# A change to a kernel

A Trainium2 kernel in Tile. Each change is traced through the code before it is run; then its result is given, and at the end why.

## The inputs

From the reference program:

~~~python
kernel_name = 'mk_decoder_postln_d4_seqx_r8_d4c26f'
~~~

The reference program's inputs, by name, type and shape:

~~~text
x: float32 [64, 64, 256]
ctx_2048: float32 [64, 64, 256]
mask_1xSxS2_ff0: float32 [1, 64, 64]
L0_attn_q_w: float32 [256, 256]
L0_attn_q_b: float32 [256]
L0_attn_k_w: float32 [16, 256]
L0_attn_k_b: float32 [16]
L0_attn_v_w: float32 [16, 256]
L0_attn_v_b: float32 [16]
L0_attn_o_w: float32 [256, 256]
L0_attn_o_b: float32 [256]
L0_ffn_wq_gate: int32 [704, 256]
L0_ffn_s_gate: float32 [704]
L0_ffn_wq_up: int32 [704, 256]
L0_ffn_s_up: float32 [704]
L0_ffn_wq_down: int32 [256, 704]
L0_ffn_s_down: float32 [256]
L1_attn_Wq: float32 [256, 2048]
L1_attn_bq: float32 [2048]
L1_attn_Wk: float32 [256, 128]
L1_attn_bk: float32 [128]
L1_attn_Wv: float32 [256, 128]
L1_attn_bv: float32 [128]
L1_attn_Wo: float32 [2048, 256]
L1_attn_bo: float32 [256]
L1_xattn_gamma: float32 []
L1_ffn_W_g: float32 [1024, 256]
L1_ffn_W_u: float32 [1024, 256]
L1_ffn_W_d: float32 [256, 1024]
L2_attn_w_qkv: float32 [768, 256]
L2_attn_w_swiglu: float32 [2048, 256]
L2_attn_w_out: float32 [256, 1024]
L2_xattn_w: float32 [256]
L2_xattn_u: float32 [256]
L2_ffn_weight: bfloat16 [256, 256]
L2_ffn_bias: bfloat16 [256]
L3_attn_Wq: float32 [256, 2048]
L3_attn_Wk: float32 [256, 2048]
L3_attn_Wv: float32 [256, 2048]
L3_attn_Wproj: float32 [2048, 256]
L3_attn_q_rms_w: float32 [128]
L3_attn_k_rms_w: float32 [128]
L3_attn_subln_w: float32 [128]
L3_xattn_Wq: float32 [256, 2048]
L3_xattn_bq: float32 [2048]
L3_xattn_Wk: float32 [256, 512]
L3_xattn_bk: float32 [512]
L3_xattn_Wv: float32 [256, 512]
L3_xattn_bv: float32 [512]
L3_xattn_Wo: float32 [2048, 256]
L3_xattn_qn_w: float32 [128]
L3_xattn_kn_w: float32 [128]
L3_ffn_w_fc: float32 [1024, 256]
L3_ffn_w_proj: float32 [256, 1024]
~~~

## The kernel

This version passes the check below. Parts that the changes do not touch are left out, as marked.

~~~python
import math
from contextlib import ExitStack
from types import SimpleNamespace
import concourse.bass as bass
import concourse.tile as tile
from concourse import bass_isa, mybir
from concourse.masks import make_identity
from concourse._compat import with_exitstack
F32 = mybir.dt.float32
BF16 = mybir.dt.bfloat16
FP8 = mybir.dt.float8e4
I32 = mybir.dt.int32
# ... lines 13 to 16 left out
P = 128
D = 256
S = 64
TG = 4
NTOK = TG * P
# ... lines 22 to 26 left out
class Linear:
    def __init__(self, dec, shared):
        self.dec, self.nc, nc = dec, dec.nc, dec.nc
# ... lines 30 to 32 left out
        self.bias = new([D], BF16, "l2_fb")
# ... lines 34 to 38 left out
        nc.vector.tensor_scalar(self.wq, w, rws, None, ALU.mult, saturate=False)
        self.cols = dec.small(dec.n_groups, "xmax", bufs=1)
    def all_max(self, col, tag):
        nc, dec = self.nc, self.dec
# ... lines 43 to 51 left out
    def scales(self):
        nc, dec = self.nc, self.dec
        col = dec.small(1, "xmax1", bufs=1)
        nc.vector.tensor_reduce(col, self.cols, AX.X, ALU.max)
        xs, self.rxs = self.all_max(col, "x")
        self.sc = dec.small(1, "xsws", bufs=1)
        nc.vector.tensor_tensor(self.sc, xs, self.ws, ALU.mult)
    def parts(self, g, pool, bank):
        nc, dec = self.nc, self.dec
        x, st = dec.X[g], {}
        def turn():
            st["ps"] = [dec.transpose4([x[:, t, c * P : (c + 1) * P] for t in range(TG)], "xt") for c in range(2)]
        def quantized():
            st["xq"] = pool.tile([P, 2, NTOK], FP8, tag="xq8", name="xq8", bufs=1)
            for c in range(2):
                nc.vector.tensor_scalar(st["xq"][:, c, :], st["ps"][c], self.rxs, None, ALU.mult, saturate=False)
        def tiles(t0):
            ps = bank("o8").rearrange("p (t d) -> p t d", t=2)
            for i in range(2):
                at = (t0 + i) * P
                for c in range(2):
                    nc.tensor.matmul(
                        ps[:, i, :], st["xq"][:, c, at : at + P], self.wq[:, c, :], start=c == 0, stop=c == 1
                    )
            y = pool.tile([P, 2, D], BF16, tag="y8", name="y8", bufs=1)
            nc.scalar.activation(y, ps, AF.Copy, scale=self.sc)
            nc.vector.tensor_tensor(y, y, self.bias.unsqueeze(1).broadcast_to([P, 2, D]), ALU.add)
            nc.vector.tensor_tensor(x[:, t0 : t0 + 2, :], y, x[:, t0 : t0 + 2, :], ALU.add)
        ends = dec.normalized_parts(x, x)
        return [turn, quantized, lambda: tiles(0), lambda: tiles(2), *ends]
    def first(self, pool, bank, fill):
# ... lines 83 to 89 stand in the diff
        mv = dec.smallp.tile([P, TG, 2], F32, tag="bnmv", name="bnmv", bufs=4)
        rstd, nb = dec.small(TG, "rstd", bufs=4), dec.small(TG, "nmr", bufs=4)
        def product(t):
            cols = slice(t * P, (t + 1) * P)
            for c in range(2):
# ... lines 95 to 101 left out
            nc.scalar.activation(y[:, t, :], self.banks[:, t % 2, :], AF.Copy, scale=self.sc)
        def rows(t):
            st = dec.smallp.tile([P, 6], F32, tag="bnst1", name="bnst1", bufs=4)
            r, b = rstd[:, t : t + 1], nb[:, t : t + 1]
            nc.vector.tensor_tensor(y[:, t, :], y[:, t, :], self.bias, ALU.add)
            nc.vector.tensor_tensor(x[:, t, :], y[:, t, :], x[:, t, :], ALU.add)
            nc.vector.bn_stats(st, x[:, t, :])
            nc.vector.bn_aggr(mv[:, t, :], st)
            dec.rsqrt(r, mv[:, t, 1:2], 1.0, 1e-5)
            nc.vector.scalar_tensor_tensor(b, mv[:, t, 0:1], -1.0, r, ALU.mult, ALU.mult)
# ... lines 112 to 124 stand in the diff
                self.dram[g, t, i] = dec.tc.dram_tile([P, 512], F32, name=f"l3x_kv{i}_{g}_{t}")
        self.units = list(self.dram)
        self.tiles = set(tiles)
    def load(self):
        self.w = self.dec.keys_values_weight("l3x_wkv0")
    def fill(self, n, pool, tag, bufs, banks, copy):
        dec = self.dec
        while n and self.units:
            n -= 1
            g, t, i = self.units.pop(0)
            ps = dec.bank("kv", bufs=banks)
            for c in range(2):
                dec.nc.tensor.matmul(
                    ps, dec.CT[g][:, c, t * P : (t + 1) * P], self.w[:, i, c, :], start=c == 0, stop=c == 1
                )
            out = pool.tile([P, 512], F32, tag=tag, name="kv", bufs=bufs)
            copy(out, ps)
            dec.nc.scalar.dma_start(out=self.dram[g, t, i], in_=out)
class L1Ffn:
    EPS = 1e-8
    def __init__(self, dec, shared):
        self.dec, self.nc, self.shared, self.state = dec, dec.nc, shared, {}
        self.ident = shared.tile([P, P], BF16, tag="ident", name="ident")
        self.nc.vector.tensor_copy(self.ident, dec.ident)
    def load(self):
        dec, names = self.dec, ("l1_wg", "l1_wu", "l1_wd")
# ... lines 151 to 154 left out
        for w, out, name in zip(self.raw, self.out, names):
            n = dec.ins[name].shape[1]
            dec.load(w.rearrange("p (c n) -> p c n", n=n), dec.ins[name].rearrange("(c p) n -> p c n", p=P))
            self.signs.append(out.rearrange("p (c n) -> p c n", n=n))
# ... lines 159 to 170 left out
    def quantize(self, g, pool=None):
        nc, dec, pool = self.nc, self.dec, pool or self.shared
# ... lines 173 to 176 left out
        st = {}
# ... lines 178 to 198 left out
    def turn(self, g, banks, row_banks, pool=None):
        nc, dec, pool = self.nc, self.dec, pool or self.shared
        xq, am = self.state[g]
        flat = lambda ps: ps if len(ps.shape) == 2 else ps.rearrange("p i n -> p (i n)")
        ps = flat(banks).bitcast(BF16).rearrange("p (c n) -> p c n", c=2)
        for c in range(2):
            for t in range(TG):
                nc.tensor.transpose(ps[:, c, t * P : (t + 1) * P], xq[:, t, c * P : (c + 1) * P], self.ident)
        xt = pool.tile([P, 2, NTOK], BF16, tag="xt", name="xt")
        nc.scalar.copy(xt, ps)
        ps = flat(row_banks)
        for t in range(TG):
            nc.tensor.matmul(
                ps[:, t * P : (t + 1) * P], am[:, t : t + 1].broadcast_to([P, P]), dec.ident, start=True, stop=True
            )
        rows = pool.tile([P, NTOK], F32, tag="rows", name="rows")
        nc.scalar.copy(rows, ps)
        self.state[g] = xt, rows, am
class Decoder:
# ... lines 218 to 220 left out
        self.n_groups = ins["x"].shape[0] // NTOK
        self.turn = 0
    def pool(self, ctx, name, bufs=2, **kw):
        return ctx.enter_context(self.tc.tile_pool(name=name, bufs=bufs, **kw))
    def copy(self, out, in_):
        self.turn ^= 1
        if self.turn:
            self.nc.scalar.copy(out, in_)
        else:
            self.nc.vector.tensor_copy(out, in_)
    def bank(self, name, tag="mm", bufs=4):
        return self.psum.tile([P, 512], F32, tag=tag, name=name, bufs=bufs)
    def small(self, n, tag, bufs=6):
        return self.smallp.tile([P, n], F32, tag=tag, name=tag, bufs=bufs)
    def rsqrt(self, out, in_, scale, eps):
        nc = self.nc
        nc.vector.tensor_scalar(out, in_, scale, eps, ALU.mult, ALU.add)
        n = out.shape[-1]
        nc.gpsimd.tensor_tensor(out, out, self.neg_half[:, :n], ALU.pow)
    def transpose4(self, in_blocks, name):
        ps = self.bank(name, tag="tr", bufs=2)
        for j, blk in enumerate(in_blocks):
            self.nc.tensor.transpose(ps[:, j * P : (j + 1) * P], blk, self.ident)
        return ps
    def transposed(self, src, pool, tag, bufs=None):
        xt = pool.tile([P, 2, NTOK], F32, tag=tag, name=tag, bufs=bufs)
        for c in range(2):
            ps = self.transpose4([src[:, t, c * P : (c + 1) * P] for t in range(TG)], tag)
            self.copy(xt[:, c, :], ps)
        return xt
    def mean_rstd(self, src, n_tiles, eps):
# ... lines 252 to 254 left out
        st = self.smallp.tile([P, n_tiles, 6 * parts], F32, tag="bnst", name="bnst", bufs=4)
        mv = self.smallp.tile([P, n_tiles, 2], F32, tag="bnmv", name="bnmv", bufs=4)
        for t in range(n_tiles):
            for i in range(parts):
                nc.vector.bn_stats(
                    st[:, t, 6 * i : 6 * i + 6], src[:, t, i * 512 : min(n, (i + 1) * 512)]
                )
            nc.vector.bn_aggr(mv[:, t, :], st[:, t, :])
        rstd = self.small(n_tiles, "rstd", bufs=4)
        self.rsqrt(rstd, mv[:, :, 1], 1.0, eps)
        return mv, rstd
    def layernorm(self, out, z, eps=1e-5):
        mv, rstd = self.mean_rstd(z, TG, eps)
        for t in range(TG):
# ... lines 269 to 274 stand in the diff
    def normalized_parts(self, out, z):
        nc, st = self.nc, {}
        def statistics():
            mv, rstd = self.mean_rstd(z, TG, 1e-5)
            st["mv"], st["rstd"] = mv, rstd
        def apply():
            nb = self.small(TG, "nmr", bufs=4)
            rstd = st["rstd"]
            nc.vector.scalar_tensor_tensor(nb, st["mv"][:, :, 0], -1.0, rstd, ALU.mult, ALU.mult)
            for t in range(TG):
                nc.scalar.activation(
                    out[:, t, :], z[:, t, :], AF.Identity, bias=nb[:, t : t + 1], scale=rstd[:, t : t + 1]
                )
        return [statistics, apply]
    def softmax_rows(self, p, scores, n, scale, sums):
        nc = self.nc
        nb = self.small(n, "nb", bufs=8)
        nc.vector.tensor_reduce(nb, scores, AX.X, ALU.max, negate=True)
        if scale != 1.0:
            nc.vector.tensor_scalar_mul(nb, nb, scale)
        for i in range(n):
            nc.scalar.activation(
# ... lines 297 to 299 left out
                bias=nb[:, i : i + 1],
                scale=scale,
                accum_out=sums[:, i : i + 1],
            )
    def pipeline(self, items, stages):
        state = {}
        for step in range(len(items) + len(stages) - 1):
            for s in reversed(range(len(stages))):
                i = step - s
                if 0 <= i < len(items):
                    state[i] = stages[s](*items[i], state.get(i))
                    if s == len(stages) - 1:
                        del state[i]
# ... lines 313 to 328 left out
    def add_row(self, ps, row, start=False, stop=True):
        self.nc.tensor.matmul(ps, self.ones_row, row, start=start, stop=stop)
    def run(self, layers):
        tc, nc, ctx = self.tc, self.nc, self.ctx
        self.const = self.pool(ctx, "const", 1)
        self.smallp = self.pool(ctx, "small", 4)
        self.xpool = self.pool(ctx, "xpool", 1)
        self.ring = self.pool(ctx, "ring", 8)
        self.X, self.CT, self.cns, self.l3_rows = [], [], [], []
        for g in range(self.n_groups):
            self.X.append(self.xpool.tile([P, TG, D], F32, tag=f"x{g}", name=f"x{g}"))
            self.CT.append(self.xpool.tile([P, 2, NTOK], F32, tag=f"ct{g}", name=f"ct{g}"))
# ... lines 341 to 345 left out
        steps = [
# ... lines 347 to 360 left out
    def load_context(self, g):
        rows = slice(g * NTOK, (g + 1) * NTOK)
# ... lines 363 to 367 left out
    def constants(self):
# ... lines 369 to 403 left out
        for r in range(4):
            rows = self.in8[r * 32 : (r + 1) * 32, :]
            keep(rows, [[-8, 4]], 0, 1, 0.0)
            keep(rows, [[8, 4]], 7, -1, 0.0)
    def tile_sum(self, state, g, t, z, a, b):
        nc = self.nc
        if t == 0:
            state[g, "mv"] = self.smallp.tile([P, TG, 2], F32, tag="bnmv", name="bnmv", bufs=4)
        st = self.smallp.tile([P, 6], F32, tag="bnst1", name="bnst1", bufs=4)
# ... lines 413 to 415 left out
    def group_end(self, state, g, x, z, parts=1):
        nc, mv = self.nc, state.pop((g, "mv"))
        rstd, nb = self.small(TG, "rstd", bufs=4), self.small(TG, "nmr", bufs=4)
        self.rsqrt(rstd, mv[:, :, 1], 1.0, 1e-5)
        def apply(ts):
            if ts[0] == 0:
                nc.vector.scalar_tensor_tensor(nb, mv[:, :, 0], -1.0, rstd, ALU.mult, ALU.mult)
            for i in ts:
                nc.scalar.activation(
                    x[:, i, :], z[:, i, :], AF.Identity, bias=nb[:, i : i + 1], scale=rstd[:, i : i + 1]
                )
        n = TG // parts
        return [lambda i=i: apply(range(i * n, i * n + n)) for i in range(parts)]
    def channel_attention(self, state, p_tile, vt_tile, z_tile, s_banks, o_bank):
        nc = self.nc
        half = lambda b: slice(b * S, (b + 1) * S)
        scale = 1.0 / 16.0
# ... lines 433 to 485 left out
    def l0_attn(self, ctx):
# ... lines 487 to 489 left out
        wk = ctx.enter_context(self.tc.tile_pool(name="l0a", bufs=2, reuse_waits="tile"))
# ... lines 491 to 499 left out
        half = lambda b: slice(b * S, (b + 1) * S)
        rows = lambda r: slice(32 * r, 32 * r + 32)
        wide = lambda a: a.unsqueeze(2).broadcast_to([P, 16, S])
        groups, state = {}, {}
        def prepare(g):
            xt = wk.tile([P, 2, NTOK], F32, tag="xt", name="xt", bufs=1)
            qT = wk.tile([P, 2, NTOK], F32, tag="qT", name="qT")
# ... lines 507 to 511 left out
            def turn():
                for c in range(2):
                    ps = self.transpose4([self.X[g][:, t, c * P : (c + 1) * P] for t in range(TG)], "xt")
                    nc.scalar.copy(xt[:, c, :], ps)
# ... lines 516 to 520 left out
            def keys_values():
# ... lines 522 to 528 left out
                vs = wk.tile([P, TG, 16], F32, tag="vs", name="vs")
# ... lines 530 to 540 left out
            def queries(h):
                if h == 0:
                    nc.gpsimd.tensor_tensor(xb, self.X[g], ob.unsqueeze(1).broadcast_to([P, TG, D]), ALU.add)
                else:
                    v, vs = groups.pop((g, "v"))
# ... lines 546 to 553 left out
        def scores(g, t):
            qT, kbd = groups[g][:2]
# ... lines 556 to 582 left out
        def turned(s):
            pts = []
            for h in range(2):
# ... lines 586 to 588 left out
                pt = wk.tile([P, 4, P], F32, tag="pt", name="pt", bufs=4)
# ... lines 590 to 616 left out
        tiles = [(g, t) for g in range(self.n_groups) for t in range(TG)]
# ... lines 618 to 622 left out
            lambda: wk.tile([P, 4, P], F32, tag="pt", name="pt", bufs=4)[:, :2].rearrange("p b (e s) -> p b e s", e=2),
# ... lines 624 to 637 left out
                    ended(*tiles[i - 4], state.pop((i - 4, "ps")))
# ... lines 639 to 661 left out
                    state[i - 3, "ps"] = output(*tiles[i - 3], state.pop((i - 3, "o")))
# ... lines 663 to 672 left out
        wk = ctx.enter_context(self.tc.tile_pool(name="l0b", bufs=2, reuse_waits="tile"))
# ... lines 674 to 696 left out
        state, ends = {}, []
# ... lines 698 to 705 left out
        def turn(g):
            xt = wk.tile([P, 2, NTOK], F32, tag="xt", name="xt")
            for c in range(2):
                ps = self.bank("xt", tag="gu", bufs=3)
                for t in range(TG):
                    nc.tensor.transpose(ps[:, t * P : (t + 1) * P], self.X[g][:, t, c * P : (c + 1) * P], self.ident)
                nc.vector.tensor_copy(xt[:, c, :], ps)
            state[g, "xt"] = xt
# ... lines 714 to 728 left out
                    self.psum.tile([P, 2, D], F32, tag="acc", name="acc", bufs=2) for _ in range(2)
# ... lines 730 to 787 left out
        wo, half, raw = self.l1w[2:]
# ... lines 789 to 798 left out
        nc, xt = self.nc, self.l1_xt[:, g % 2]
        for c, copy in enumerate((nc.vector.tensor_copy, nc.scalar.copy)):
# ... lines 801 to 807 left out
        wk = ctx.enter_context(self.tc.tile_pool(name="l1a", bufs=2, reuse_waits="tile"))
# ... lines 809 to 812 left out
        state, ends = {}, []
# ... lines 814 to 846 left out
            pt = wk.tile([P, TG, P], F32, tag="pt", name="pt")
# ... lines 848 to 866 left out
                    pss.append(self.psum.tile([P, 2, D], F32, tag="acc", name="o", bufs=2))
# ... lines 868 to 872 left out
                state[g, "mv"] = self.smallp.tile([P, TG, 2], F32, tag="bnmv", name="bnmv", bufs=4)
            for i in range(2):
                t = 2 * half + i
                st = self.smallp.tile([P, 6], F32, tag="bnst1", name="bnst1", bufs=4)
# ... lines 877 to 915 left out
    def l1_xattn(self, ctx, shared, later, first):
        nc, ins = self.nc, self.ins
        wk = self.pool(ctx, "l1x", 2)
        bank = lambda name: self.psum.tile([P, 2, D], F32, tag="b", name=name, bufs=8)
        gamma = self.spread(self.const, "l1_gamma", 1)
        scale = 1.0 / math.sqrt(8.0)
        NB = 4
# ... lines 923 to 942 left out
        state = {}
# ... lines 944 to 956 left out
        def scored(new, old, j, half):
# ... lines 958 to 966 left out
            for n in range(2):
# ... lines 968 to 971 left out
                for k, ps in enumerate(sks):
                    x_, c_, rows = xr[old % NB], cr[old % NB], group(rb + k)
# ... lines 974 to 1045 left out
        def normalized(g):
            z = state.pop((g, "z"))
            mv, rstd = self.mean_rstd(z, TG, 1e-5)
# ... lines 1049 to 1052 left out
        tiles = [(g, t) for g in range(self.n_groups) for t in range(TG)]
# ... lines 1054 to 1057 left out
        before, turn, wait, units = None, None, 0, 0
        first.load()
        ahead = first.weights() + first.quantize(0) + [lambda: first.turn(0, bank("xt"), bank("rows"))]
        with self.tc.manual_schedule(engines=engines):
            for step in range(n + 2):
# ... lines 1063 to 1081 left out
                turn = new
# ... lines 1083 to 1085 left out
    def quantized_rows(self, out, src, n_tiles, n, eps, work, levels):
        nc = self.nc
        mv, rstd = self.mean_rstd(src, n_tiles, eps)
# ... lines 1089 to 1093 left out
        nc.vector.tensor_reduce(am, work, AX.X, ALU.max, apply_absolute_value=True)
# ... lines 1095 to 1097 left out
        for t in range(n_tiles):
            w, st, rt = work[:, t, :], s[:, t : t + 1], am[:, t : t + 1]
# ... lines 1100 to 1106 left out
    def l1_ffn(self, ctx, shared, later, first):
        nc = self.nc
        HC = 8
        wk = ctx.enter_context(self.tc.tile_pool(name="l1f", bufs=2, reuse_waits="tile"))
        wg, wu, wd = first.signs
        state = first.state
        def hidden(g, i):
            xt, rows, _ = state[g]
# ... lines 1115 to 1127 left out
                    self.psum.tile([P, 2, D], F32, tag="acc", name="acc", bufs=2) for _ in range(2)
# ... lines 1129 to 1172 left out
    def l2_mix(self, ctx, linear):
        nc, ins = self.nc, self.ins
        EPS, HC, NB = 1.1920929e-07, 8, NTOK // S
        wk = self.pool(ctx, "l2m", 2)
# ... lines 1177 to 1189 left out
        fill = lambda n: context.fill(n, wk, "hid", 4, 3, nc.scalar.copy)
# ... lines 1191 to 1195 left out
        state = {}
# ... lines 1197 to 1215 left out
            xt = wk.tile([P, 2, NTOK], F32, tag="xt", name="xt")
# ... lines 1217 to 1268 left out
        def down(g, i):
# ... lines 1270 to 1272 left out
                    self.psum.tile([P, 2, D], F32, tag="acc", name="acc", bufs=2) for _ in range(2)
# ... lines 1274 to 1281 left out
            x, acc = self.X[g], state.pop((g, "acc"))
# ... lines 1283 to 1288 left out
        def recurrence(g):
# ... lines 1290 to 1300 left out
                pq = wk.tile([P, 2, NTOK], F32, tag="xt" if own else "pq", name="pq", bufs=2 if own else 1)
# ... lines 1302 to 1356 left out
            steps = [part for parts in zip(*halves) for half in parts for part in half]
            return steps, finish
        def mixing(g):
            def two(t):
                qkv(g, t)
                mixed(g, t - 1)
            return [
                lambda: start(g), lambda: qkv(g, 0), lambda: two(1), lambda: two(2), lambda: two(3),
# ... lines 1365 to 1369 left out
        with self.tc.manual_schedule(engines={mybir.EngineType.PE}):
            ended(mixing(0))
            slots = [(g, i) for g in range(self.n_groups) for i in range(HC)]
            parts, behind, done = [], [], []
            for n in range(len(slots) + 2):
                if n < len(slots):
                    g, i = slots[n]
                    if i == 0:
                        parts = mixing(g + 1) if g + 1 < self.n_groups else []
                    hidden(g, i)
                if n >= 2:
                    down(*slots[n - 2])
                    if slots[n - 2][1] == HC - 1:
                        g = slots[n - 2][0]
                        if g < self.n_groups - 1:
                            steps, before = recurrence(g)
                            if g < self.n_groups - 2:
                                steps += [lambda: None, lambda f=before: ended(f())]
                            behind += [(n + 2, part) for part in steps]
                if n == len(slots) - 1:
                    h = state[slots[n][0], "h", slots[n][1]]
                    nc.scalar.activation(self.small(1, "none", bufs=1), h[:, 0:1], AF.Exp, scale=0.0)
# ... lines 1392 to 1396 left out
                if parts:
                    parts.pop(0)()
            ended(part for _, part in behind)
        with self.tc.manual_schedule(engines={mybir.EngineType.PE, mybir.EngineType.DVE}):
# ... lines 1401 to 1414 stand in the diff
            outputs0()
            divided0()
            sums1()
            largest()
# ... lines 1419 to 1421 left out
    def head_rms(self, wk, ps, out, eps, tag):
# ... lines 1423 to 1426 left out
        r = self.small(4, "hr" + tag)
        nc.vector.tensor_reduce(r, sq, AX.X, ALU.add)
        self.rsqrt(r, r, 1.0 / P, eps)
        nc.vector.tensor_tensor(out, p3, r.unsqueeze(2).broadcast_to([P, 4, P]), ALU.mult)
    def heads_transposed(self, wk, src, tag, scale=None, bufs=2):
        ps = self.transpose4([src[:, h, :] for h in range(4)], tag)
        out = wk.tile([P, 4, P], F32, tag=tag, name=tag, bufs=bufs)
        flat = out.rearrange("p h t -> p (h t)")
        if scale is None:
            self.copy(flat, ps)
        else:
            nc = self.nc
            nc.scalar.activation(flat, ps, AF.Copy, scale=scale)
        return out
    def project(self, ps, lhs, w, cols, bias=None):
        for c in range(2):
            self.nc.tensor.matmul(ps, lhs(c), w(c, cols), start=c == 0, stop=c == 1 and bias is None)
        if bias is not None:
            self.add_row(ps, bias)
    def head_probs(self, wk, qT, kT, bias, kv_shared):
        nc = self.nc
        ps = self.bank("s")
        for h in range(4):
            k = kT if kv_shared else kT[:, h, :]
            nc.tensor.matmul(ps[:, h * P : (h + 1) * P], qT[:, h, :], k, start=True, stop=True)
# ... lines 1452 to 1459 left out
    def head_values(self, wk, s, sm, v, kv_shared):
        nc = self.nc
        pt = self.heads_transposed(wk, s, "pt")
        ps = self.bank("pv")
# ... lines 1464 to 1477 left out
    def head_units(self):
        return [(g, t, hb) for g in range(self.n_groups) for t in range(TG) for hb in range(4)]
    def big_weight(self, name):
        ws = []
        for i in range(2):
# ... lines 1483 to 1490 left out
            ws.append(w)
# ... lines 1492 to 1497 left out
    def distances(self, pool):
        nc = self.nc
        half = lambda b: slice(b * S, (b + 1) * S)
        dist = pool.tile([P, S], F32, tag="dist", name="dist", bufs=1)
        for b in range(2):
            nc.gpsimd.iota(
                dist[half(b)], pattern=[[1, S]], base=0, channel_multiplier=-1, allow_small_or_imprecise_dtypes=True
            )
        nc.vector.tensor_scalar_min(dist, dist, 0.0)
        bias = pool.tile([P, 16, S], F32, tag="bias", name="bias", bufs=1)
        start = 2.0 ** (-(2.0 ** -(math.log2(16) - 3)))
        for h in range(16):
            nc.vector.scalar_tensor_tensor(
                bias[:, h, :], dist, start * start**h, self.causal64, ALU.mult, ALU.add
            )
        return bias
    def l3_attentions(self, ctx, linear):
        wk = ctx.enter_context(self.tc.tile_pool(name="l3a", bufs=2, reuse_waits="tile"))
# ... lines 1516 to 1521 stand in the diff
            for i in range(2 * n + 3):
                at = lambda j: row[j] if 0 <= j < len(row) else (None, j)
                def do(stage, name, *a):
                    which, j = at(i - stage)
# ... lines 1526 to 1531 left out
                if i <= n:
                    do(2, "value")
                    do(1, "turn", 0)
                    if not turning:
                        do(0, "query", 0)
                    do(1, "turn", 1)
# ... lines 1538 to 1546 left out
                    if turning:
                        two.load_biases()
# ... lines 1549 to 1551 left out
                else:
                    do(2, "value")
                    if i == n + 1:
                        two.load_output()
                    do(1, "turn", 0)
                    do(0, "query", 0)
                    do(1, "key_turned")
                    do(1, "turn", 1)
                    queries = i % 2 or i >= 2 * n or two.ready(i - n)
# ... lines 1561 to 1564 left out
                    do(1, "scores")
                    do(2, "turned")
                    if queries:
                        do(0, "query", 1)
                    if not i % 2:
# ... lines 1570 to 1577 stand in the diff
        nc = self.nc
        EPS = 1e-5
        fill = lambda n: self.context.fill(n, wk, "q", 3, 2, nc.scalar.copy)
        qw, kw, sw = self.column("l3a_qw"), self.column("l3a_kw"), self.column("l3a_sw")
        both = wk.tile([P, 1], F32, tag="both", name="both", bufs=1)
        nc.vector.tensor_scalar(both, kw, qw, 1.0 / math.sqrt(P), ALU.mult, ALU.mult)
        half = lambda b: slice(b * S, (b + 1) * S)
        wide = lambda a, n: a.unsqueeze(2).broadcast_to([P, a.shape[1], n])
        xts, zs, state, accs = {}, {}, {}, {}
        def projected(i, w, u, tag, bufs):
            g, t, hb = steps[i]
            xt = xts[g]
            ps = self.bank("p", bufs=2)
            cols = slice((2 * hb + u) * 512, (2 * hb + u + 1) * 512)
            self.project(ps, lambda c: xt[:, c, t * P : (t + 1) * P], lambda c, n: w[c][:, n], cols)
            out = wk.tile([P, 4, P], F32, tag=tag, name=tag, bufs=bufs)
            self.copy(out.rearrange("p h d -> p (h d)"), ps)
# ... lines 1595 to 1599 left out
        def query(i, u):
            if u == 0:
                state[i, "r"] = self.small(8, "hrq")
# ... lines 1603 to 1605 left out
            self.rsqrt(r, r, 1.0 / P, EPS)
            state[i, "q", u] = q
        def key(i, u):
            k = projected(i, wkk, u, "k", 2)
            r = self.small(4, "hrk")
            squares(k, r)
            self.rsqrt(r, r, 1.0 / P, EPS)
            nc.gpsimd.tensor_tensor(k, k, wide(r, P), ALU.mult)
            state[i, "k", u] = k
        def value(i):
            for u in range(2):
# ... lines 1617 to 1623 stand in the diff
            kT = self.heads_transposed(wk, state.pop((i, "k", u)), "kT", both, bufs=3)
            state[i, "T", u] = qT, kT
        def scores(i):
            hb = steps[i][2]
            ps = self.bank("s", tag="s", bufs=1)
            for h in range(8):
                qT, kT = state[i, "T", h // 4]
                for b in range(2):
                    nc.tensor.matmul(
                        ps[half(b), h * S : (h + 1) * S], qT[:, h % 4, half(b)], kT[:, h % 4, half(b)],
# ... lines 1634 to 1637 left out
            nc.vector.tensor_tensor(s, s, bias[:, 8 * hb : 8 * hb + 8, :], ALU.add)
            m, sm = self.small(8, "mxx"), self.small(8, "smx")
# ... lines 1640 to 1645 left out
        def turned(i):
            s = state[i, "s"][0]
            ps = self.transpose4([s[:, 2 * j : 2 * j + 2, :].rearrange("p h k -> p (h k)") for j in range(4)], "pt")
            pt = wk.tile([P, 4, P], F32, tag="pt", name="pt")
            self.copy(pt.rearrange("p j q -> p (j q)"), ps)
            state[i, "pt"] = pt
        def values(i):
            pt, sm = state.pop((i, "pt")), state.pop((i, "s"))[1]
            pss = [self.bank("y", tag="y", bufs=2) for _ in range(2)]
            for j in range(4):
                for b in range(2):
                    for h2 in range(2):
                        h = 2 * j + h2
                        v = state[i, "v", h // 4][0 if b == h2 else 1]
                        nc.tensor.matmul(
                            pss[h2][half(b), j * P : (j + 1) * P], pt[half(h2), j, half(b)], v[half(h2), h % 4, :],
# ... lines 1662 to 1665 left out
            for h2 in range(2):
# ... lines 1667 to 1670 left out
                ys.append(y)
# ... lines 1672 to 1679 left out
        def outputs_turned(i):
            state[i, "yt"] = [self.heads_transposed(wk, y, "yt", bufs=2) for y in state.pop((i, "y"))]
        def output(i):
            g, t, hb = steps[i]
            yts = state.pop((i, "yt"))
            if hb == 0:
                accs[g, t] = self.bank("acc", tag="acc", bufs=1)
            acc = accs[g, t]
            for h in range(8):
                n = 8 * hb + h
                nc.tensor.matmul(
                    acc[:, :D], yts[h % 2][:, h // 2, :], wp[n // 8][:, (n % 8) * D : (n % 8 + 1) * D],
                    start=n == 0, stop=n == 15,
                )
            if hb == 1:
                x, z = self.X[g], zs[g]
                nc.vector.tensor_tensor(z[:, t, :], acc[:, :D], x[:, t, :], ALU.add)
                if t == TG - 1:
                    self.layernorm(x, z)
        def start(i):
            g, t, hb = steps[i]
            if (t, hb) == (0, 0):
                if g + 1 < self.n_groups:
                    ahead[:] = linear.parts(g + 1, wk, bank)
                zs[g] = wk.tile([P, TG, D], F32, tag="z", name="z", bufs=1)
            if g == 0 and hb == 0:
                ps = self.transpose4([self.X[0][:, t, c * P : (c + 1) * P] for c in range(2)], "xt")
# ... lines 1707 to 1714 stand in the diff
                    ahead.pop(0)()
            if (t, hb) == (TG - 1, 0) and g + 1 < self.n_groups:
                xts[g + 1] = self.transposed(self.X[g + 1], wk, "xt")
        ahead, bank = [], lambda name: self.bank(name, bufs=2)
        linear.first(wk, bank, fill)
        (wq, wkk), wv, wp = self.l3a_qk, self.big_weight("l3a_wv"), self.big_weight("l3a_wproj")
        bias = self.distances(wk)
        xts[0] = wk.tile([P, 2, NTOK], F32, tag="xt", name="xt")
        return SimpleNamespace(
            start=start, value=value, turn=turn, query=query, outputs_turned=outputs_turned, key=key,
            turned=turned, scores=scores, output=output, values=values, end=end,
        )
    def l3_xattn(self, wk, steps):
# ... lines 1728 to 1741 left out
        def load_biases():
            both_ = wk.tile([P, 2, 512], F32, tag="bias", name="biases", bufs=1)
# ... lines 1744 to 1748 left out
        half = lambda b: slice(b * S, (b + 1) * S)
        xts, zs, tiles, state, context = {}, {}, {}, {}, self.context
# ... lines 1751 to 1762 left out
        def biased(i, name, bias):
            t = state.pop((i, name))
            flat = t.rearrange("p h d -> p (h d)")
            nc.gpsimd.tensor_tensor(flat, flat, bias, ALU.add)
            return t
        def projected(lhs, w, cols, bias, tag, bufs):
# ... lines 1769 to 1771 left out
            nc.vector.tensor_tensor(out.rearrange("p h d -> p (h d)"), ps, bias, ALU.add)
            return out
        def query(i, u):
            g, t, hb = steps[i]
            if u == 0:
                state[i, "r"] = self.small(8, "hrq")
                if hb == 0:
# ... lines 1779 to 1782 left out
                    r = self.small(4, "hrk")
# ... lines 1784 to 1786 left out
            cols = slice((2 * hb + u) * 512, (2 * hb + u + 1) * 512)
            q = projected(
                lambda c: xts[g][:, c, t * P : (t + 1) * P], lambda c, n: w.q[c][:, n], cols, w.bq[:, cols], "q", 3
# ... lines 1790 to 1792 left out
        def late(i):
            g, t, hb = steps[i]
            if hb == 0:
                if ready(i):
                    v = biased(i, "v", w.bv)
                else:
                    v = projected(cs(g, t), lambda c, n: w.kv[:, 1, c, n], slice(0, 512), w.bv, "v", 2)
                vs = wk.tile([P, 4, P], F32, tag="vs", name="vs")
                for b in range(2):
# ... lines 1802 to 1808 stand in the diff
                tiles[g, t, "k"] = self.heads_transposed(wk, state.pop((i, "k")), "kT", both, bufs=3)
        def scores(i):
            g, t, hb = steps[i]
            kT, qT, r = tiles[g, t, "k"], [state.pop((i, "T", u)) for u in range(2)], state.pop((i, "r"))
            ps = self.bank("s", tag="s", bufs=1)
            for h in range(8):
                for b in range(2):
                    nc.tensor.matmul(
                        ps[half(b), h * S : (h + 1) * S], qT[h // 4][:, h % 4, half(b)], kT[:, 2 * hb + h // 4, half(b)],
# ... lines 1818 to 1823 left out
            m, sm = self.small(8, "mxx"), self.small(8, "smx")
# ... lines 1825 to 1827 left out
            nc.vector.tensor_reduce(sm, s, AX.X, ALU.add)
            nc.vector.reciprocal(sm, sm)
            nc.gpsimd.tensor_tensor(s, s, wide(sm), ALU.mult)
            state[i, "s"] = s
        def turned(i):
# ... lines 1833 to 1839 stand in the diff
            pt, (v, vs) = state.pop((i, "pt")), tiles[g, t, "v"]
            pss = [self.bank("y", tag="y", bufs=2) for _ in range(2)]
            for u in range(2):
                for b in range(2):
                    for h2 in range(2):
                        out = pss[h2].rearrange("p (u j b q) -> p u j b q", u=2, j=2, b=2)
                        nc.tensor.matmul(
                            out[:, u, :, b, :], (v if b == h2 else vs)[half(h2), 2 * hb + u, :],
                            pt[half(h2), 2 * u : 2 * u + 2, half(b)], start=True, stop=True,
                        )
            yts = []
            for h2 in range(2):
                yt = wk.tile([P, 4, P], F32, tag=("y", "yt")[h2], name="yt", bufs=2)
                self.copy(yt.rearrange("p j q -> p (j q)"), pss[h2])
                yts.append(yt)
            state[i, "yt"] = yts
        def output(i):
            g, t, hb = steps[i]
            yts = state.pop((i, "yt"))
            if hb == 0:
                tiles[g, t, "acc"] = self.bank("acc", tag="acc", bufs=1)
            acc = tiles[g, t, "acc"]
            for h in range(8):
                n = 8 * hb + h
                nc.tensor.matmul(
                    acc[:, :D], yts[h % 2][:, h // 2, :], w.o[n // 8][:, (n % 8) * D : (n % 8 + 1) * D],
                    start=n == 0, stop=n == 15,
                )
# ... lines 1868 to 1883 stand in the diff
                ahead.extend(self.l3_prepare(len(self.l3_rows)))
            if ahead:
                ahead.pop(0)()
        ahead = []
        cs = lambda g, t: lambda c: self.CT[g][:, c, t * P : (t + 1) * P]
        return SimpleNamespace(
            load=load, load_biases=load_biases, load_output=load_output, rows=rows, turn=turn, query=query,
            late=late, ready=ready, key_turned=key_turned, turned=turned, scores=scores, output=output, values=values, end=end,
        )
    def ternary(self, name):
# ... lines 1894 to 1897 left out
        col, gam = self.small(1, "tcol", bufs=2), self.small(1, "tgam", bufs=2)
        nc.vector.tensor_reduce(col, w, AX.X, ALU.add, apply_absolute_value=True)
        nc.gpsimd.partition_all_reduce(gam, col, P, bass_isa.ReduceOp.add)
        nc.vector.tensor_scalar_mul(gam, gam, 1.0 / (P * WCOLS))
        thr = self.small(2, "tthr", bufs=2)
# ... lines 1903 to 1910 left out
    def l3_quantized(self, out, src, n):
        nc, st = self.nc, {}
        def statistics():
            mv, rstd = self.mean_rstd(src, n, 1e-6)
            nb = self.small(n, "nmr", bufs=4)
            nc.vector.scalar_tensor_tensor(nb, mv[:, :, 0], -1.0, rstd, ALU.mult, ALU.mult)
            st["nb"], st["rstd"] = nb, rstd
        def normalized(ts):
            for t in ts:
                nc.scalar.activation(
                    out[:, t, :], src[:, t, :], AF.Identity, bias=st["nb"][:, t : t + 1], scale=st["rstd"][:, t : t + 1]
                )
        def clipped():
            am, s = self.small(n, "am"), self.small(n, "qs")
# ... lines 1925 to 1931 left out
        half = (n + 1) // 2
        return [statistics, lambda: normalized(range(half)), lambda: normalized(range(half, n)), clipped]
    def l3_prepare(self, g):
        rows = self.CT[g].rearrange("p c n -> p (c n)").rearrange("p (t d) -> p t d", t=TG)
        self.l3_rows.append(rows)
        return self.l3_quantized(rows, self.X[g], TG)
    def l3_turn_first(self, c):
        if c < 2:
            self.l3_first = self.CT[self.n_groups - 1]
            rows = self.l3_rows[0]
            ps = self.transpose4([rows[:, t, c * P : (c + 1) * P] for t in range(TG)], "xt")
            self.nc.scalar.copy(self.l3_first[:, c, :], ps)
    def l3_ffn(self, ctx):
        nc = self.nc
        HID = 1024
        wfc, gfc = self.ternary("l3f_wfc")
        wpr, gpr = self.ternary("l3f_wproj")
# ... lines 1949 to 1960 stand in the diff
            for i in range(2):
                ps = self.bank("h")
                for c in range(2):
                    nc.tensor.matmul(
# ... lines 1965 to 1967 left out
                nc.scalar.activation(h[:, 0, i * 512 : (i + 1) * 512], ps, AF.Gelu, scale=gfc)
# ... lines 1969 to 1972 left out
        def turned(h):
            ht = wk.tile([P, 8, P], F32, tag="ht", name="ht")
            for i in range(2):
                ps = self.transpose4([h[:, 0, (4 * i + j) * P : (4 * i + j + 1) * P] for j in range(4)], "ht")
                nc.scalar.copy(ht[:, 4 * i : 4 * i + 4, :].rearrange("p j t -> p (j t)"), ps)
            return ht
        def output(g, t, ht):
            x = self.X[g]
            ps = self.bank("o", tag="acc", bufs=2)
# ... lines 1982 to 1985 left out
            mv, rstd = self.mean_rstd(z, 1, 1e-5)
            nc.vector.tensor_scalar(x[:, t, :], z[:, 0, :], mv[:, 0, 0:1], rstd, ALU.subtract, ALU.mult)
        tiles = [(g, t) for g in range(self.n_groups) for t in range(TG)]
        n = len(tiles)
        with self.tc.manual_schedule(engines={mybir.EngineType.PE}):
            for g in range(len(self.l3_rows), AHEAD):
                for part in self.l3_prepare(g):
                    part()
            groups[0] = self.l3_first
            parts, hts = [], {}
            for i in range(n + 3):
                for j in range(i - 3, i - 2 if i < n else min(i - 1, n)):
                    if j in state:
                        hts[j] = turned(state.pop(j))
                if i < n:
# ... lines 2001 to 2009 stand in the diff
                    parts.pop(0)()
@with_exitstack
def decoder_kernel(ctx: ExitStack, tc: tile.TileContext, ins, out, layers):
    Decoder(ctx, tc, ins, out).run(layers)
def _laid_out(i):
    import numpy as np
    row = lambda a: a.reshape(1, -1)
    cols = lambda a: a.reshape(-1, P).T
    T = np.transpose
    tokens = i["x"].shape[0] * i["x"].shape[1]
    return {
        "x": i["x"].reshape(tokens, D),
        "ctx": i["ctx_2048"].reshape(tokens, D),
        "ctxT": T(i["ctx_2048"].reshape(tokens, D)),
        "mask": i["mask_1xSxS2_ff0"].reshape(S, S),
        "l0_qw": T(i["L0_attn_q_w"]),
        "l0_kw": np.concatenate([T(i["L0_attn_k_w"])] * 8, axis=1),
        "l0_vw": T(i["L0_attn_v_w"]),
        "l0_ow": T(i["L0_attn_o_w"]),
# ... lines 2029 to 2032 left out
        "l0_wg": T(i["L0_ffn_wq_gate"]),
        "l0_sg": row(i["L0_ffn_s_gate"]),
        "l0_wu": T(i["L0_ffn_wq_up"]),
        "l0_su": row(i["L0_ffn_s_up"]),
        "l0_wd": T(i["L0_ffn_wq_down"]),
# ... lines 2038 to 2046 left out
        "l1_wg": T(i["L1_ffn_W_g"]),
# ... lines 2048 to 2092 left out
~~~

## The check

Each version is built for the chip and then run in the instruction-level simulator with its race detector on. The run must end, and the outputs must be finite and agree with the reference within bounds. A version can fail by a data race, a semaphore race, a deadlock, NaN or inf, wrong values, a read of memory that it has not written, or a refusal by the build. The simulator fills memory that was never written with NaN and refuses most reads of bytes that still belong to an earlier tile. Tile gives a tile its slot at its first write; tiles of one tag take their slots in the order in which the code first writes them, while other ready work may be reordered; a deadlock over slots is found when the kernel is built.

## Change 1, to the kernel above

~~~diff
--- before.py
+++ after.py
@@ -83,7 +83,7 @@
         nc, dec = self.nc, self.dec
         x = dec.X[0]
         ps = [dec.transpose4([x[:, t, c * P : (c + 1) * P] for t in range(TG)], "xt") for c in range(2)]
-        fill(5)
+        fill(6)
         self.scales()
         xq = pool.tile([P, 2, NTOK], FP8, tag="xq8", name="xq8", bufs=1)
         y = pool.tile([P, TG, D], BF16, tag="s", name="y8f")
@@ -112,13 +112,13 @@
             nc.scalar.activation(x[:, t, :], x[:, t, :], AF.Identity, bias=b, scale=r)
         for t in range(TG):
             product(t)
-        fill(2)
+        fill(4)
         for t in range(TG):
             rows(t)
 class ContextRows:
     def __init__(self, dec):
         self.dec = dec
-        tiles = [(g, t) for g in range(dec.n_groups) for t in range(TG)][3::2][:14]
+        tiles = [(g, t) for g in range(dec.n_groups) for t in range(TG)][1::2][:15]
         self.dram = {}
         for g, t in tiles:
             for i in range(2):
@@ -269,6 +269,19 @@
             self.nc.vector.tensor_scalar(
                 out[:, t, :], z[:, t, :], mv[:, t, 0:1], rstd[:, t : t + 1], ALU.subtract, ALU.mult
             )
+    def tile_normalized(self, z, x, a):
+        nc = self.nc
+        st = self.smallp.tile([P, 6], F32, tag="bnst1", name="bnst1", bufs=4)
+        mv = self.smallp.tile([P, TG, 2], F32, tag="bnmv", name="bnmv", bufs=4)[:, 0]
+        r, b = (self.small(TG, tag, bufs=4)[:, 0:1] for tag in ("rstd", "nmr"))
+        nc.vector.tensor_tensor(z, a, x, ALU.add)
+        nc.vector.bn_stats(st, z)
+        nc.vector.bn_aggr(mv, st)
+        self.rsqrt(r, mv[:, 1:2], 1.0, 1e-5)
+        def apply():
+            nc.vector.scalar_tensor_tensor(b, mv[:, 0:1], -1.0, r, ALU.mult, ALU.mult)
+            nc.scalar.activation(x, z, AF.Identity, bias=b, scale=r)
+        return apply
     def normalized(self, out, z):
         for part in self.normalized_parts(out, z):
             part()
@@ -1401,14 +1414,14 @@
             fill(3)
             statistics, apply, largest = before()
             statistics()
-            fill(1)
+            fill(2)
             (keys0, keys1, *factors, sums0, outputs0, divided0, sums1, outputs1, divided1), finish = recurrence(
                 self.n_groups - 1
             )
             keys0()
             keys1()
             ended(factors)
-            fill(17)
+            fill(15)
             self.l3a_qk.append(self.big_weight("l3a_wk"))
             sums0()
             apply()
@@ -1516,6 +1529,7 @@
         steps = [(g, t, hb) for g in range(self.n_groups) for t in range(TG) for hb in range(2)]
         n = len(steps)
         none = lambda *a: None
+        self.row_ends = []
         with self.tc.manual_schedule(engines={mybir.EngineType.PE}):
             one, two = self.l3_attn(wk, steps, linear), self.l3_xattn(wk, steps)
             row = [(one, i) for i in range(n)] + [(two, i) for i in range(n)]
@@ -1570,8 +1584,10 @@
                         do(0, "late")
                     do(2, "values")
                 do(0, "end")
-                if i == n - 2:
-                    two.rows(0)
+                while self.row_ends:
+                    self.row_ends.pop(0)()
+                if i in (n - 3, n - 2):
+                    two.rows(0, i - n + 3)
                 if i == n - 1:
                     two.load()
     def l3_attn(self, wk, steps, linear):
@@ -1617,7 +1633,8 @@
                 v = projected(i, wv, u, "v", 2)
                 vs = wk.tile([P, 4, P], F32, tag="vs", name="vs")
                 for b in range(2):
-                    nc.sync.dma_start(out=vs[half(b)], in_=v[half(1 - b)])
+                    eng = nc.scalar if i >= len(steps) - 3 else nc.sync
+                    eng.dma_start(out=vs[half(b)], in_=v[half(1 - b)])
                 state[i, "v", u] = v, vs
         def turn(i, u):
             qT = self.heads_transposed(wk, state.pop((i, "q", u)), "qT", bufs=3)
@@ -1707,8 +1724,8 @@
                 self.copy(xts[0][:, :, t * P : (t + 1) * P], ps[:, :D].rearrange("p (c n) -> p c n", c=2))
         def end(i):
             g, t, hb = steps[i]
-            if i < len(wp):
-                nc.scalar.activation(wp[i], wp[i], AF.Copy, scale=sw)
+            if i in (1, 2):
+                nc.scalar.activation(wp[i - 1], wp[i - 1], AF.Copy, scale=sw)
             if ahead:
                 ahead.pop(0)()
                 if len(ahead) == 5:
@@ -1802,7 +1819,11 @@
                     nc.sync.dma_start(out=vs[half(b)], in_=v[half(1 - b)])
                 tiles[g, t, "v"] = v, vs
         def turn(i, u):
-            state[i, "T", u] = self.heads_transposed(wk, state.pop((i, "q", u)), "qT", bufs=3)
+            ps = self.transpose4([state[i, "q", u][:, h, :] for h in range(4)], "qT")
+            qT = wk.tile([P, 4, P], F32, tag="qT", name="qT", bufs=3)
+            nc.scalar.copy(qT.rearrange("p h t -> p (h t)"), ps)
+            del state[i, "q", u]
+            state[i, "T", u] = qT
         def key_turned(i):
             g, t, hb = steps[i]
             if hb == 0:
@@ -1833,7 +1854,7 @@
             s = state.pop((i, "s"))
             ps = self.transpose4([s[:, 2 * j : 2 * j + 2, :].rearrange("p h k -> p (h k)") for j in range(4)], "pt")
             pt = wk.tile([P, 4, P], F32, tag="pt", name="pt")
-            self.copy(pt.rearrange("p j q -> p (j q)"), ps)
+            nc.scalar.copy(pt.rearrange("p j q -> p (j q)"), ps)
             state[i, "pt"] = pt
         def values(i):
             g, t, hb = steps[i]
@@ -1868,16 +1889,16 @@
             if hb == 1:
                 if t == 0:
                     zs[g] = wk.tile([P, TG, D], F32, tag="z", name="z", bufs=1)
-                x, z = self.X[g], zs[g]
-                nc.vector.tensor_tensor(z[:, t, :], acc[:, :D], x[:, t, :], ALU.add)
-                if t == TG - 1:
-                    self.layernorm(x, z)
-        def rows(g):
-            xts[g] = self.transposed(self.X[g], wk, "xt")
+                self.row_ends.append(self.tile_normalized(zs[g][:, t, :], self.X[g][:, t, :], acc[:, :D]))
+        def rows(g, c):
+            if c == 0:
+                xts[g] = wk.tile([P, 2, NTOK], F32, tag="xt", name="xt")
+            ps = self.transpose4([self.X[g][:, t, c * P : (c + 1) * P] for t in range(TG)], "xt")
+            nc.scalar.copy(xts[g][:, c, :], ps)
         def end(i):
             g, t, hb = steps[i]
-            if (t, hb) == (TG - 1, 0) and g + 1 < self.n_groups:
-                rows(g + 1)
+            if t == TG - 1 and g + 1 < self.n_groups:
+                rows(g + 1, hb)
             if hb == 1 and i + 1 < len(steps) and ready(i + 1):
                 loaded(i + 1)
             if len(steps) - i in (12, 8):
@@ -1949,12 +1970,11 @@
         AHEAD = 2
         wk = self.pool(ctx, "l3f", 2)
         groups, state = {}, {}
-        def turn(g):
-            xt = wk.tile([P, 2, NTOK], F32, tag="xt", name="xt")
-            for c in range(2):
-                ps = self.transpose4([self.l3_rows[g][:, t, c * P : (c + 1) * P] for t in range(TG)], "xt")
-                nc.scalar.copy(xt[:, c, :], ps)
-            groups[g] = xt
+        def turn(g, c):
+            if c == 0:
+                groups[g] = wk.tile([P, 2, NTOK], F32, tag="xt", name="xt")
+            ps = self.transpose4([self.l3_rows[g][:, t, c * P : (c + 1) * P] for t in range(TG)], "xt")
+            nc.scalar.copy(groups[g][:, c, :], ps)
         def hidden(g, t):
             xt = groups[g]
             h = wk.tile([P, 1, HID], F32, tag="h", name="h", bufs=4)
@@ -2001,9 +2021,9 @@
                     g, t = tiles[i]
                     if t == 0 and g + AHEAD < self.n_groups:
                         parts += self.l3_prepare(g + AHEAD)
-                    if t == TG - 1 and g + 1 < self.n_groups:
-                        turn(g + 1)
                     state[i] = hidden(g, t)
+                    if t >= TG - 2 and g + 1 < self.n_groups:
+                        turn(g + 1, t - TG + 2)
                 if i >= 3:
                     output(*tiles[i - 3], hts.pop(i - 3))
                 if parts:
~~~

### Trace

1. The hunks, in order.
 - `first`: `fill(5)` becomes `fill(6)` and `fill(2)` becomes `fill(4)`. These touch "mm" banks (2), tag "q" (3) and the DRAM rows.
 - `ContextRows`: tiles `[3::2][:14]` become `[1::2][:15]`.
 - New `tile_normalized`: tags "bnst1", "bnmv", "rstd", "nmr" of `smallp`.
 - l2 tail: `fill(1)` to 2, `fill(17)` to 15.
 - `l3_attentions`: a list `row_ends`, drained after `do(0, "end")`; `two.rows(0)` is split over i = n-3 and n-2.
 - - `value`: the swap copies of the last three steps are issued from scalar.
 - `one.end`: scaling of `wp` moves to i = 1, 2.
 - `l3_xattn`: `turn` and `turned` copy on ScalarE; `output` ends per tile; `rows` takes a half c; `end` calls it for both hb.
 - `l3_ffn`: `turn` is split by c and moved after `hidden`.

2. Fill counts. Old printed sum: 3+1+17+5+2 = 28, which is 14 tiles × 2. New: 3+2+15+6+4 = 30 = 15 × 2. The old count agrees with 8 groups (32 tiles, n = 64 steps): old tiles 3,5..29, new tiles 1,3..29. Every unit is popped before `l3_xattn` reads. `while n and self.units` also guards against an excess. The fills read `CT[g]` before `l3_prepare` reuses any CT as rows. Tile (7,3), index 31, stays computed from `CT[7]` as before.

3. Could tile 1, newly ready, be read before it is loaded? In `two`, `if hb == 1 and i + 1 < len(steps) and ready(i + 1)` now fires in `end(1)`, loop i = n+1. `query(2, 0)` and `late(2)` belong to i = n+2, and the biases are loaded inside the `i <= n` branch. The DRAM tile was written by `dec.nc.scalar.dma_start(out=self.dram[g, t, i]...)` long before, and Tile orders the DMA read after it. The data exists in time.

4. Could that early load close a slot cycle on "k" or "v" (2 slots each)? `late` of tile 0 has taken one v slot at i = n, so the two v tiles of `one.value(63)` go one after the other through the other slot at i = n+1, and `do(2, "values")` in the same pass reads them for the last time before `do(0, "end")`. The loaded v then takes one slot. Tile 0's v keeps the other and is freed by `values(1)` at n+3, and tile 2's v follows at n+4. Tile 1's v is freed by `values(3)` at n+5, before `end(5)` loads tile 3. For k, `one.turn` of step 63 pops its k tiles at i = n, and tile 0's k goes in `key_turned` at n+1, ahead of `end(1)`. Tile 0's `late` runs in the turning pass, i = n; tile 0's and tile 1's v need two slots only, once `values(63)` is past. The alternating pattern then equals that of later tiles, with one unready and one ready tile in flight.

5. `tile_normalized` operands. `a` is `acc[:, :D]`, the only PSUM input of the add; z and x are SBUF. `mv` is `[P, TG, 2][:, 0]`, so [P, 2]; `bn_aggr(mv, st)` takes the same shape as `mv[:, t, :]`. `r` and `b` are [P, 1] slices; `neg_half[:, :1]` matches. `pow` on GpSimd touches SBUF only. The same-engine chain stats → aggr → tensor_scalar needs semaphores by the Trainium skill's VectorE page (the DRAIN does not make a read-after-write safe); Tile generates them. Only columns that are written are read. The tags exist with equal shapes, so there is no space growth.

6. Is every `apply` issued, and before a reader? `output` appends within the body and the `while self.row_ends` loop stands after all stages printed, since only `rows` and `load` follow. With range(2n+3), the last pass i = 2n+2 gives stage 3 the index 2n-1, so the last tile is appended and drained there if `output` is stage 3, which the range implies. `b` gets its slot at its first write in `apply`, and nothing between append and drain needs more than four "rstd" or "nmr" tiles: one quantization group at most holds another.

7. z, one slot. `zs[g]` is made at t = 0, hb = 1; the preceding group's tile 3 is normalized two passes earlier. `one`'s last `self.layernorm(x, z)` is at pass 66, and `two`'s first z write at pass 68. No cycle.

8. X now changes tile by tile. Who still needs old `X[g]`? `rows(g)` reads it during group g-1's tile 3, before group g's first output at three passes after its step 1. The residual read is of the same tile t, inside `tile_normalized`. `l3_prepare` for groups 0 and 1 starts at steps 52 and 56, when those groups are finished. No stale or overwritten read.

9. `rows` halves. For g = 0: c = 0 at pass 61 allocates `xts[0]`, c = 1 at pass 62; `query(0, 0)` of `two` is at pass 64. The tag "xt" has 2 slots: `xts[7]` of `one` and the slot of `xts[6]`, last read by `value(55)` at pass 57. So pass 61 is free. For g+1: hb = 0 then hb = 1 at steps 8g+6 and 8g+7, read at 8g+8. `xts[1]` at pass 70 takes the slot of `one`'s `xts[7]`, last read at pass 65. Both halves are written before the read.

10. `wp` scaling. `wp[0]` at end(1), `wp[1]` at end(2). The first use is `output(0)` at pass 3 with n = 0..7, i.e. `wp[0]`; `wp[1]` is used by output(1) at pass 4. If the output stage were 2, `wp[0]` would be read unscaled at pass 2 only if its scale came later, but end(1) precedes it. `wp[1]` would be used at pass 3, after end(2). Both cases hold. `i in (1, 2)` indexes 0 and 1, and the two-element list comes from `for i in range(2)`.

11. DMA from scalar for steps 61..63: SBUF to SBUF, F32 to F32, 64 partitions, plain, so HWDGE on ACT is legal. `vs` halves are disjoint. The DMA page warns that completion is not FIFO across DMAs; Tile waits on each one's completion before `values` reads `vs`.

12. `two.turn`: transposes read `state[i, "q", u]`, then `del` removes it; the key T is set as before. `qT` is F32 [P, 4, P] with three slots, written once its bank is full. `turned` copies on ScalarE, which may read PSUM and write SBUF. The parity of `self.copy` changes later engine choices only, and both engines are legal for those copies.

13. `l3_ffn`: at t = 2 `turn(g+1, 0)`, at t = 3 `turn(g+1, 1)`, next pass `hidden(g+1, 0)`. Rows of g+1 must be quantized by t = 2 of g. For g ≥ 1 their four parts were popped over the four passes of g-1. For g = 0, `l3_rows[1]` is prepared before, either in `two.end` or by the leading loop. The "xt" pair holds g and g+1; the slot of g-1 has had its last `hidden`. `groups[0]` is `CT[7]`, rewritten by `l3_prepare(7)` only at g = 5. The "tr" banks (2) see one transpose set per call. Closed.

14. `first` with `fill(6)`: two "tr" banks are held over the fills, while fills use "mm" and "q" only, and each q tile is released by its own DMA. `fill(4)` between `product` and `rows` needs nothing that `rows` frees. No cycle appears.

15. Weighing. No fault was found. The riskiest new access is the earlier use of stored context rows for tile 1 at the layer change, closed by `do(2, "values")` preceding `do(0, "end")` and by `loaded(i + 1)` at pass n+1. What remains is the unseen placement of some stages. The forecast is a pass.

Verdict before the run: it passes the check (chance of passing: 86 in 100).

### Result

The version passed the check. It also gave the right result on a Trainium2 chip.

## Why change 1 passed

A near version produced NaN or inf:

~~~text
NonfiniteError: l3x_kv0_7_3_14169 has 65536 nan elements, 100%
~~~

From that version to this one:

~~~diff
--- before.py
+++ after.py
@@ -119,5 +119,5 @@
     def __init__(self, dec):
         self.dec = dec
-        tiles = [(g, t) for g in range(dec.n_groups) for t in range(TG)][1::2]
+        tiles = [(g, t) for g in range(dec.n_groups) for t in range(TG)][1::2][:15]
         self.dram = {}
         for g, t in tiles:
~~~

The place where it could most easily have broken is the count of context rows. `ContextRows` queues two units per tile, and only `fill` computes and stores them. The printed calls after the change are `fill(3)`, `fill(2)`, `fill(15)`, `fill(6)` and `fill(4)`, which is 30 units. `[1::2][:15]` gives tile indices 1, 3, ..., 29, so 15 tiles and exactly 30 units. The old kernel matched in the same way: 3+1+17+5+2 = 28 units for 14 tiles.

Without `[:15]` the near version takes 16 tiles, 32 units. `self.units.pop(0)` goes in order, so the last two, (7, 3, 0) and (7, 3, 1), are never popped. Their DRAM tiles exist and the tile counts as stored, but nothing writes them. The message agrees: `l3x_kv0_7_3` is i = 0, g = 7, t = 3, and 65536 is 128 × 512, every element. It also shows at least eight groups, which fits the eight taken here.

With the cut, tile (7, 3) is likely projected directly from `CT[7]` by `query` (keys) and `late` (values); `ready` itself is left out. The deciding rule, that each tile in the set needs both its units filled before it is read, comes from the code; the NaN is the simulator's fill of unwritten memory, from the message. The passing version also ran correctly on the chip. What the near version would give there is not run.

The trace in hindsight. The forecast was right. Step 2 decided it: 3+2+15+6+4 = 30 = 15 × 2, with index 31 left out of the set. That is the line that the near version breaks. The final step ranked the early read of tile 1 as the riskiest access instead, but step 2 had closed the real risk. Step 4 counted the v slots around tile 0's `late`, and step 6 took `output` as stage 3 from the loop range. The pass settles that no slot deadlock arises from either in the build, and the chip run shows the right result. Step 2 also relied on unseen lines holding no further `fill` call; the message naming `kv0_7_3` fits that.

To carry over. When a change alters both a work list and the hard-coded counts that drain it, add up every drain call against the list length, and name the last entries that would stay unwritten but be treated as ready.
